# A change to a kernel

A Trainium2 kernel in raw Bass. Each change is traced through the code before it is run; then its result is given, and at the end why.

## The inputs

The reference program's inputs, by name, type and shape:

~~~text
L0_attn_a_x: float32 [16, 512, 128]
L0_attn_a_Wqk: float32 [128, 256]
L0_attn_a_bqk: float32 [256]
L0_attn_a_Wv: float32 [128, 128]
L0_attn_a_bv: float32 [128]
L0_attn_a_Wn: float32 [128, 16]
L0_attn_a_bn: float32 [16]
L0_attn_a_Wo: float32 [128, 128]
L0_attn_a_bo: float32 [128]
L0_attn_b_wq: float32 [128, 128]
L0_attn_b_bq: float32 [128]
L0_attn_b_wk: float32 [128, 128]
L0_attn_b_bk: float32 [128]
L0_attn_b_wv: float32 [128, 128]
L0_attn_b_bv: float32 [128]
L0_attn_b_wo: float32 [128, 128]
L0_attn_b_bo: float32 [128]
L0_ffn_router_w: float32 [128, 16]
L0_ffn_gate_w: float32 [16, 128, 128]
L0_ffn_up_w: float32 [16, 128, 128]
L0_ffn_down_w: float32 [16, 128, 128]
~~~

## The kernel

This version passes the check below. Parts that the changes do not touch are left out, as marked.

~~~python
from contextlib import ExitStack
import concourse.bass as bass
from concourse import mybir
F32 = mybir.dt.float32
BF16 = mybir.dt.bfloat16
I32 = mybir.dt.int32
U32 = mybir.dt.uint32
ALU = mybir.AluOpType
ACT = mybir.ActivationFunctionType
AX = mybir.AxisListType
P = 128
D = 128
H = 16
DH = D // H
GH = 4
NG = H // GH
E = 16
K = 2
B = 16
SEQ = 512
TB = SEQ // P
T = B * SEQ
NT = T // P
CAP = -(-T * K * 5 // (E * 4))
UT = 2
UR = UT * P
SPAN = K * CAP + UR
UNITS = 80
GU = 2
GT = GU * UT
GROUPS = UNITS // GU
NX = 4
assert UNITS >= T * K // UR + E - 1 and GROUPS % NX == 0
DUMMY = E * SPAN
UNSENT = DUMMY + UR
ZROW = UNITS * UR
TOPU = 6
# ... lines 38 to 43 stand in the diff
EPS = 1e-5
SCALE = float(DH) ** -0.5
CALLS = B + 3
LNMAX = -(-K * CAP // UR)
def build(nc, w, out):
    ctx = ExitStack()
    with ctx:
        def sb(name, shape, dt=F32):
            return ctx.enter_context(nc.sbuf_tensor(name, shape, dt))
        def pb(name):
            return ctx.enter_context(nc.psum_tensor(name, [P, 512], F32))
        def sem(name):
            return ctx.enter_context(nc.semaphore(name))
        disp = nc.dram_tensor("disp", [DUMMY + UR, D], F32).ap()
        ybuf = nc.dram_tensor("ybuf", [ZROW + P, D], F32).ap()
        qparts = [nc.dram_tensor(f"qparts{h}", [3, P, SEQ], BF16).ap() for h in range(2)]
        kparts = [nc.dram_tensor(f"kparts{h}", [3, P, SEQ], BF16).ap() for h in range(2)]
        xs = sb("xs", [P, NT, D])
        sent = sb("sent", [P, NT * K])
        expt = sb("expt", [P, NT * K])
        slots = sb("slots", [P, NT * K], I32)
        wts = sb("wts", [P, NT * K])
        gu_w = sb("gu_w", [P, E, 2 * D])
        dn_w = sb("dn_w", [P, E, D])
        rt_w = sb("rt_w", [P, E])
        a_wq = sb("a_wq", [P, D])
        a_wk = sb("a_wk", [P, D])
        a_wkv = sb("a_wkv", [P, 2 * D])
        a_wn = sb("a_wn", [P, E])
        a_wnr = sb("a_wnr", [P, D])
        a_wo = sb("a_wo", [P, D])
        b_wq = sb("b_wq", [P, D])
        b_wk = sb("b_wk", [P, D])
        b_wqv = sb("b_wqv", [P, 2 * D])
        b_wo = sb("b_wo", [P, D])
        cols = sb("cols", [P, 6])
        a_kvb = sb("a_kvb", [P, 2 * D])
        b_qvb = sb("b_qvb", [P, 2 * D])
        a_bo = sb("a_bo", [P, D])
        b_bo = sb("b_bo", [P, D])
        ident = sb("ident", [P, P])
        ones = sb("ones", [P, P])
        zeros = sb("zeros", [P, UT * D])
        onesb = sb("onesb", [P, P], BF16)
        before = sb("before", [P, P], BF16)
        causal = sb("causal", [P, P])
        block8 = sb("block8", [P, P])
# ... lines 91 to 214 left out
        bank = [pb(f"bank{i}") for i in range(2)] + [pair[i // 2][:, i % 2, :] for i in range(2 * RING)]
        names = ("w_in w_in2 stacks_zero vm_zero consts0 consts1 consts2 consts3 ms0 ms1 wnr x_in0 x_in1 bias_added " + " ".join(f"{k}_{n}" for k in ("att", "ffn") for n in "xn_ready tp_done xT_ready".split()) + " stats moments rs rstd_ready "
                 ""
                 "x1_ready logits_done lmax_done lsub_done lexp_done lsum_done linv_done top_done topi_done topf_done oneh_done "
                 "rank_done rkoh_done rk_done ohnew_done ohsum_done keep_done sbase_done soff_done sval_done sgo_done slots_ready "
# ... lines 220 to 233 left out
        def settle(eng):
            eng.sem_inc(s["settled"], 1)
        AHEAD = 16
        def each_batch(eng, body):
# ... lines 238 to 242 left out
            body(B - 2, B // 2 - 1, 0, fetch=False)
            body(B - 1, B // 2 - 1, 1, next=False, fetch=False)
        @block.sync
        def _(sp):
            for h in range(2):
                sp.sem_inc(s[f"y_out{h}"], AHEAD)
# ... lines 249 to 261 left out
            def stacks(n, i, h):
# ... lines 263 to 266 left out
                for m, (cq, ck) in enumerate(PRODUCTS):
                    rows = slice(m * DH, (m + 1) * DH)
                    for stack, parts, c in ((stackq, qparts, cq), (stackk, kparts, ck)):
                        sp.dma_start(stack[h][rows, :, :], parts[h][c].rearrange("(d h) t -> d h t", h=H)).then_inc(
# ... lines 271 to 297 left out
            def experts(layer):
# ... lines 299 to 333 left out
                sp.sem_inc(s["stored_all"], 1)
# ... lines 335 to 344 left out
        def _(pool):
            pool.sem_inc(s["xnf_free"], 2)
# ... lines 347 to 387 left out
            def send(g, i, h):
# ... lines 389 to 397 left out
                pool.sem_inc(s["xnf_free"], 1)
            def fetch(g, h):
                pool.wait_ge(s["slg_ready"], g + 1)
                settle(pool)
                for j in range(TB * K):
                    pool.indirect_dma_start(
                        out=yg[h][:, j, :], out_offset=None, in_=ybuf,
                        in_offset=bass.IndirectOffsetOnAxis(ap=slg[h][:, j:j + 1], axis=0),
                    ).then_inc(s[f"got{h}"], 16)
            def fetched(i, h):
                pool.wait_ge(s[f"got{h}"], (i + 1) * 16 * TB * K)
                pool.sem_inc(s["fetched"], 1)
            def add_bias(b, g, row):
                pool.wait_ge(s["att_xn_ready"], g + 1)
                settle(pool)
                xb = xs[:, tiles_of(b), :]
                pool.tensor_tensor(xb, xb, row[:, :].unsqueeze(1).to_broadcast([P, TB, D]), ALU.add).then_inc(s["bias_added"], 1)
            pool.wait_ge(s["w_in"], 16 * 13)
            def rests(n, k, q):
                pool.wait_ge(s["first_parts"], n + 1)
                settle(pool)
                pool.tensor_tensor(restq[:, :], qTs[q][:, :], part[0][:, 0, :], ALU.subtract)
                pool.tensor_tensor(restk[:, :], kTs[k][:, :], part[1][:, 0, :], ALU.subtract).then_inc(s["rest_ready"], 1)
                pool.wait_ge(s["second_parts"], n + 1)
                settle(pool)
                pool.tensor_tensor(part[0][:, 2, :], restq[:, :], part[0][:, 1, :], ALU.subtract)
                pool.tensor_tensor(part[1][:, 2, :], restk[:, :], part[1][:, 1, :], ALU.subtract).then_inc(s["third_parts"], 1)
            def masked_v(b, h, c, first=False):
                pool.wait_ge(s["tok_ready"], 2 * b + 2)
                if not first:
                    pool.wait_ge(s["pv_done"], (b - 1) * UA + GH * (c + 1))
                settle(pool)
                dst = vm[:, c, :].rearrange("p (j x) -> p j x", x=VSTEP)[:, :, 0:D].rearrange(
                    "p j (g y) -> p j g y", y=GH * DH)[:, :, :, 0:DH]
                src = toks[h][:, c, D:2 * D].rearrange("p (g j d) -> p j g d", g=NG, j=GH)
                pool.tensor_copy(dst, src).then_inc(s["vm_ready"], 1)
            def attention_a(b, u, h, last=True, next=True, fetch=True):
                if last:
                    add_bias(b - 1, b - 1, a_bo)
                if next:
                    rests(b + 1, 0, 1 - h)
                    for c in range(TB - 1):
                        masked_v(b + 1, 1 - h, c)
                if last:
                    send(b - 1, u + h - 1, 1 - h)
                if next:
                    masked_v(b + 1, 1 - h, TB - 1)
            rests(0, 0, 0)
            pool.wait_ge(s["vm_zero"], 1)
            for c in range(TB):
                masked_v(0, 0, c, True)
            each_batch(pool, attention_a)
            add_bias(B - 1, B - 1, a_bo)
            send(B - 1, B // 2 - 1, 1)
# ... lines 452 to 461 stand in the diff
                settle(pool)
                pool.tensor_scalar(sel[:, :], tokrow[:, :], idc[:, 0:1], None, ALU.is_equal).then_inc(s["selrow_done"], 1)
            def body(b, u, h, last=True, next=True, fetch_=True):
                if last:
                    add_bias(b - 1, b - 1 + B, b_bo)
                if fetch_:
                    fetch(b + 2, h)
                if last:
                    selected_rows(b - 1)
                if next:
                    rests(b + 1 + B, 1 - h, 0)
                if fetch_:
                    fetched(u + 1, h)
                if last:
                    send(b - 1 + B, u + h - 1 + B // 2, 1 - h)
            rests(B, 0, 0)
            each_batch(pool, lambda b, u, h, last=True, next=True, fetch=True: body(b, u, h, last, next, fetch))
            add_bias(B - 1, 2 * B - 1, b_bo)
            selected_rows(B - 1)
            send(2 * B - 1, B - 1, 1)
            pool.wait_ge(s["stored_all"], 2)
            fetch(B, 0)
            with pool.Fori(0, B // 2 - 1) as i:
                for h in range(2):
                    fetch(2 * i + h + 1 + B, 1 - h)
                    fetched(i + B // 2, h)
            fetch(2 * B - 1, 1)
            for h in range(2):
                fetched(B - 1, h)
        @block.scalar
        def _(act):
            act.sem_inc(s["hidT_ready"], 1)
            act.wait_ge(s["w_in"], 16 * 13)
            act.activation(a_wnr[:, :].rearrange("p (d h) -> p d h", h=H),
                           a_wn[:, :].unsqueeze(1).to_broadcast([P, DH, H]), ACT.Copy).then_inc(s["wnr"], 1)
            act.activation(cols[:, 2:3], cols[:, 5:6], ACT.Copy, scale=-1.0).then_inc(s["wnr"], 1)
            act.wait_ge(s["wnr"], 2)
            def turned(n, kind, dst, src=bank[0]):
                act.wait_ge(s[kind + "_tp_done"], n + 1)
                act.activation(dst[:, :], src[:, :], ACT.Copy).then_inc(s[kind + "_xT_ready"], 1)
            def apply_norm(b, n, dst, kind, q, call):
                act.wait_ge(s["rstd_ready"], call + 1)
                if kind == "ffn":
                    act.wait_ge(s["xnf_free"], n + 1)
                for j in range(TB):
                    at = q * TB + j
                    last = act.activation(dst[:, j, :], xs[:, b * TB + j, :], ACT.Identity, bias=nmr[:, at:at + 1],
# ... lines 509 to 528 left out
            def context_a(b):
                act.wait_ge(s["pv_done"], b * UA + UA)
                act.activation(ctxT[:, :], bank[1][:, :], ACT.Copy).then_inc(s["ctxT_ready"], 1)
            def attention_a(b, u, h, last=True, next=True, fetch=True):
# ... lines 533 to 536 left out
                if fetch:
# ... lines 538 to 560 left out
                def hT(g, h):
                    act.wait_ge(s["hid_tp"], g + 1 + base)
                    act.activation(hidT[h][:, :, :].rearrange("p j d -> p (j d)"), bank[1][:, :], ACT.Copy).then_inc(s["hidT_ready"], 1)
                xT(0, 0)
                silu(0, 0)
                xT(1, 1)
                silu(1, 1)
                xT(2, 0)
                hT(0, 0)
                with act.Fori(1, GROUPS // 2 - 1) as i:
                    for h in range(2):
                        silu(2 * i + h, h)
                        xT(2 * i + h + 1, 1 - h)
                        hT(2 * i + h - 1, 1 - h)
                silu(GROUPS - 2, 0)
                xT(GROUPS - 1, 1)
                hT(GROUPS - 3, 1)
                silu(GROUPS - 1, 1)
                hT(GROUPS - 2, 0)
                hT(GROUPS - 1, 1)
            experts(0)
            act.wait_ge(s["w_in2"], 16 * 13)
            def first_parts(n, k):
                act.wait_ge(s["bproj_done"], 2 * n + 1)
                act.activation(qT[:, :], bank[0][:, :], ACT.Identity, bias=cols[:, 3:4])
                act.activation(part[0][:, 0, :], bank[0][:, :], ACT.Identity, bias=cols[:, 3:4]).then_inc(s["q_parts"], 1)
                act.wait_ge(s["bproj_done"], 2 * n + 2)
                act.activation(kTs[k][:, :], bank[0][:, :], ACT.Identity, bias=cols[:, 4:5])
                act.activation(part[1][:, 0, :], bank[0][:, :], ACT.Identity, bias=cols[:, 4:5]).then_inc(s["first_parts"], 1)
            def selected_exp(b):
                act.wait_ge(s["aneg_done"], b + 1)
                act.activation(aexp[:, :], bank[1][:, :], ACT.Exp, bias=aneg[:, 0:1], scale=SCALE,
                               accum_out=asum[:, 0:1]).then_inc(s["aexp_done"], 1)
            def largest(b):
                act.wait_ge(s["mT_done"], b + 1)
                act.activation(mT[:, :], bank[0][0:H, :], ACT.Copy, scale=SCALE).then_inc(s["mTs_done"], 1)
            def turned_exp(b):
                act.wait_ge(s["aeT_done"], b + 1)
                act.activation(aexpT[:, :], bank[1][:, :], ACT.Copy).then_inc(s["aeT_ready"], 1)
            def finish(b):
                turned(b + B, "ffn", xfT)
                route_exp(b + B)
            def body(b, u, h, last=True, next=True, fetch=True):
                if last:
                    largest(b - 1)
                if next:
                    turned(b + 1 + B, "att", xnT)
# ... lines 608 to 617 stand in the diff
                if last:
                    finish(b - 1)
            apply_norm(0, B, xna, "att", 0, CALLS)
            turned(B, "att", xnT)
            first_parts(0, 0)
            second_parts(B)
            apply_norm(1, B + 1, xna, "att", 0, CALLS + 1)
            each_batch(act, body)
            largest(B - 1)
            selected_exp(B - 1)
            turned_exp(B - 1)
            apply_norm(B - 1, 2 * B - 1, xnf[1], "ffn", 0, B + 2 + CALLS)
            finish(B - 1)
            experts(1)
# ... lines 632 to 637 stand in the diff
            dve.wait_ge(s["consts2"], 1)
            dve.tensor_reduce(headof[:, :], headpos[:, :, :], AX.X, ALU.add)
            dve.tensor_reduce(inhead[:, :], block8[:, :].rearrange("p (g j d) -> p j g d", g=NG, j=GH)[:, :, :, 0],
                              AX.X, ALU.add).then_inc(s["consts3"], 1)
            def row_stats(call, batches):
                settle(dve)
                for q, b in enumerate(batches):
                    for j in range(TB):
                        last = dve.bn_stats(st[:, q * TB + j, :], xs[:, b * TB + j, :])
                last.then_inc(s["stats"], 1)
            def row_moments(call, W):
                dve.wait_ge(s["stats"], call + 1)
                settle(dve)
                for j in range(W):
                    last = dve.bn_aggr(mv[:, j, :], st[:, j, :])
                last.then_inc(s["moments"], 1)
                dve.wait_ge(s["moments"], call + 1)
                dve.tensor_scalar(lnv[:, 0:W], mv[:, 0:W, 1], EPS, None, ALU.add).then_inc(s["rs"], 1)
                dve.tensor_scalar(lnh[:, 0:W], mv[:, 0:W, 1], EPS, -0.5, ALU.add, ALU.mult)
                dve.wait_ge(s["rs"], call * 11 + 1)
                dve.tensor_scalar(lny[0][:, 0:W].bitcast(I32), lnv[:, 0:W].bitcast(I32), -0.5, float(0x5f3759df),
                                  ALU.mult, ALU.add).then_inc(s["rs"], 1)
            def newton(call, W, steps):
                for r in steps:
                    y, z = lny[r % 2], (lny[1 - r % 2] if r < 2 else rstd)
                    dve.wait_ge(s["rs"], call * 11 + 2 + 3 * r)
                    dve.tensor_tensor(lnt[:, 0:W], y[:, 0:W], y[:, 0:W], ALU.mult).then_inc(s["rs"], 1)
                    dve.wait_ge(s["rs"], call * 11 + 3 + 3 * r)
                    dve.tensor_tensor(lnu[:, 0:W], lnt[:, 0:W], lnh[:, 0:W], ALU.mult).then_inc(s["rs"], 1)
                    dve.wait_ge(s["rs"], call * 11 + 4 + 3 * r)
                    dve.scalar_tensor_tensor(out=z[:, 0:W], in0=lnu[:, 0:W], scalar=1.5, in1=y[:, 0:W],
                                             op0=ALU.add, op1=ALU.mult).then_inc(s["rs"], 1)
            def row_shift(call, W):
                dve.wait_ge(s["rs"], call * 11 + 11)
                dve.scalar_tensor_tensor(out=nmr[:, 0:W], in0=mv[:, 0:W, 0], scalar=-1.0, in1=rstd[:, 0:W],
                                         op0=ALU.mult, op1=ALU.mult).then_inc(s["rstd_ready"], 1)
            def norm(call, *batches, parts=range(5)):
                W = len(batches) * TB
                if 0 in parts:
                    row_stats(call, batches)
                if 1 in parts:
                    row_moments(call, W)
                if 2 in parts:
                    newton(call, W, (0,))
                if 3 in parts:
                    newton(call, W, (1,))
                if 4 in parts:
                    newton(call, W, (2,))
                    row_shift(call, W)
            def route_max(g, at):
                lg = at[:, 0:TB * E].rearrange("p (t e) -> p t e", e=E)
                dve.wait_ge(s["logits_done"], g + 1)
                dve.tensor_reduce(lmax[:, :], lg, AX.X, ALU.max).then_inc(s["lmax_done"], 1)
                dve.wait_ge(s["lmax_done"], g + 1)
                dve.tensor_tensor(lsub[:, :, :], lg, lmax[:, :].unsqueeze(2).to_broadcast([P, TB, E]),
                                  ALU.subtract).then_inc(s["lsub_done"], 1)
            def route_top(g):
                dve.wait_ge(s["lexp_done"], g + 1)
                settle(dve)
                for j in range(TB):
                    last = dve.max(top8[:, j, :], lexp[:, j, :])
                last.then_inc(s["top_done"], 1)
                dve.tensor_reduce(lsum[:, :], lexp[:, :, :], AX.X, ALU.add).then_inc(s["lsum_done"], 1)
                dve.wait_ge(s["top_done"], g + 1)
                settle(dve)
                for j in range(TB):
                    last = dve.max_index(top8i[:, j, :], top8[:, j, :], lexp[:, j, :])
                last.then_inc(s["topi_done"], 1)
                dve.wait_ge(s["lsum_done"], g + 1)
                dve.reciprocal(linv[:, :], lsum[:, :]).then_inc(s["linv_done"], 1)
                dve.wait_ge(s["topi_done"], g + 1)
                dve.tensor_copy(topf[:, :, :], top8i[:, :, 0:K]).then_inc(s["topf_done"], 1)
                dve.wait_ge(s["linv_done"], g + 1)
                dve.tensor_tensor(topw[:, :, :], top8[:, :, 0:K], linv[:, :].unsqueeze(2).to_broadcast([P, TB, K]), ALU.mult)
                dve.wait_ge(s["topf_done"], g + 1)
                for k in range(K):
                    last = dve.tensor_tensor(oneh[:, :, k, :], eiota[:, :].unsqueeze(1).to_broadcast([P, TB, E]),
                                             topf[:, :, k:k + 1].to_broadcast([P, TB, E]), ALU.is_equal)
                last.then_inc(s["oneh_done"], 1)
                dve.wait_ge(s["oneh_done"], g + 1)
                dve.tensor_reduce(ohnew[:, :], oneh[:, :, :, :].rearrange("p t k e -> p (k e) t"), AX.X,
                                  ALU.add).then_inc(s["ohnew_done"], 1)
                dve.tensor_scalar(sbase[:, :, :], topf[:, :, :], float(SPAN), None, ALU.mult).then_inc(s["sbase_done"], 1)
            def route_rows(b, g, h, at):
                dve.wait_ge(s["rank_done"], g + 1)
                dve.tensor_tensor(rkoh[:, :, :], at[:, P:2 * P].rearrange("p (t e) -> p t e", e=E),
                                  oneh[:, :, :, :].rearrange("p t k e -> p (t k) e"), ALU.mult).then_inc(s["rkoh_done"], 1)
                dve.wait_ge(s["ohnew_done"], g + 1)
# ... lines 726 to 732 stand in the diff
                dve.wait_ge(s["soff_done"], g + 1)
                dve.scalar_tensor_tensor(out=sval[:, :, :], in0=sbase[:, :, :], scalar=float(-UNSENT), in1=soff[:, :, :],
                                         op0=ALU.add, op1=ALU.add).then_inc(s["sval_done"], 1)
                dve.tensor_tensor(wts[:, bass.ds(b * TB * K, TB * K)].rearrange("p (t k) -> p t k", k=K),
                                  topw[:, :, :], keep[:, :, :], ALU.mult)
                dve.wait_ge(s["sval_done"], g + 1)
                dve.tensor_tensor(sgo[:, :, :], sval[:, :, :], kbase[:, :, :], ALU.add).then_inc(s["sgo_done"], 1)
                dve.wait_ge(s["sgo_done"], g + 1)
                dve.tensor_tensor(soff[:, :, :], sgo[:, :, :], keep[:, :, :], ALU.mult).then_inc(s["keep_done"], 1)
                dve.wait_ge(s["keep_done"], g + 1)
                dve.tensor_scalar(sli[h][:, :].rearrange("p (t k) -> p t k", k=K), soff[:, :, :], float(UNSENT), None,
                                  ALU.add).then_inc(s["slots_ready"], 1)
                dve.tensor_copy(expt[:, bass.ds(b * TB * K, TB * K)].rearrange("p (t k) -> p t k", k=K), topf[:, :, :])
                dve.tensor_scalar(sent[:, bass.ds(b * TB * K, TB * K)].rearrange("p (t k) -> p t k", k=K),
                                  soff[:, :, :], float(UNSENT), None, ALU.add).then_inc(s["w_ready"], 1)
            dve.wait_ge(s["w_in"], 16 * 13)
            def scaled_q(b, h):
                dve.wait_ge(s["einv_ready"], b + 1)
                dve.wait_ge(s["q_done"], b + 1)
                dve.scalar_tensor_tensor(out=qTs[h][:, :], in0=bank[0][:, :], scalar=cols[:, 0:1], in1=einv[:, :],
                                         op0=ALU.add, op1=ALU.mult).then_inc(s["qT_ready"], 1)
            def k_and_v(b, h, half):
                dve.wait_ge(s["kv_done"], 2 * b + half + 1)
                dve.tensor_tensor(toks[h][:, 2 * half:2 * half + 2, :], bank[3][:, :].rearrange("p (t n) -> p t n", t=2),
                                  a_kvb[:, :].unsqueeze(1).to_broadcast([P, 2, 2 * D]), ALU.add).then_inc(s["tok_ready"], 1)
            def masked_scores(b, n, first):
                if not (first and n < 4):
                    dve.wait_ge(s["pv_done"], b * UA + n - 3)
                dve.wait_ge(s["sc_done"], b * UA + n + 1)
                dve.tensor_tensor(pT[n % 4][:, :, :], bank[4 + n % 4].rearrange("p (j t) -> p j t", j=GH),
                                  causal[:, :].unsqueeze(1).to_broadcast([P, GH, P]), ALU.mult).then_inc(s["pT_ready"], 1)
            def masked_state(b, c):
                dve.wait_ge(s["state_done"], b * (TB - 1) + c + 1)
                dve.tensor_tensor(stm[c % 2][:, :].rearrange("p (h d) -> p h d", h=H),
                                  bank[2][:, 0:D].rearrange("p (h d) -> p h d", h=H),
                                  headof[:, :].unsqueeze(2).to_broadcast([P, H, DH]), ALU.mult).then_inc(s["stm_ready"], 1)
            def residual_a(b):
                dve.wait_ge(s["bias_added"], b + 1)
                dve.wait_ge(s["o_done"], b + 1)
                xb = xs[:, tiles_of(b), :]
                dve.tensor_tensor(xb, xb, bank[0][:, :].rearrange("p (t d) -> p t d", t=TB), ALU.add).then_inc(s["x1_ready"], 1)
                dve.wait_ge(s["x1_ready"], b + 1)
            def attention_a(b, u, h, last=True, next=True, fetch=True):
                for n in range(UA):
                    masked_scores(b, n, not last)
                    if n % NG == 2 and n // NG < TB - 1:
                        masked_state(b, n // NG)
                    if next and n == 2:
                        scaled_q(b + 1, 1 - h)
                    if last and n == 4:
# ... lines 783 to 800 stand in the diff
            scaled_q(0, 0)
            for half in range(2):
                k_and_v(0, 0, half)
            dve.wait_ge(s["x_in1"], 16)
            norm(1, 1)
            each_batch(dve, attention_a)
            b = B - 1
            residual_a(b)
            norm(B + 2, b)
            route_max(b, bank[0])
            route_top(b)
            route_rows(b, b, 1, bank[0])
            def tables(layer):
                n = [layer * 17]
                def link(ins):
                    n[0] += 1
                    ins.then_inc(s["tb"], 1)
                    dve.wait_ge(s["tb"], n[0])
                def wide(t):
                    return t[:, :]
                tc = unitcol[:, 0:1].to_broadcast([P, E])
                dve.wait_ge(s["counts_done"], layer + 1)
                link(dve.tensor_scalar(cnt[:, :, :], bank[1][:, 0:K * E].rearrange("p (k e) -> p k e", k=K),
                                       float(CAP), None, ALU.min))
                dve.tensor_tensor(tailf[:, :], ebase[:, :], cnt[:, 1, :], ALU.add)
                link(dve.tensor_tensor(ntok[:, :], cnt[:, 0, :], cnt[:, 1, :], ALU.add))
                link(dve.tensor_tensor(over[:, :, :], ntok[:, :].unsqueeze(2).to_broadcast([P, E, LNMAX]),
                                       mstep[:, :].unsqueeze(1).to_broadcast([P, E, LNMAX]), ALU.is_gt))
                link(dve.tensor_reduce(ntile[:, :], over[:, :, :], AX.X, ALU.add))
                link(dve.tensor_tensor_scan(tend[:, :], ones[:, 0:E], ntile[:, :], 0.0, ALU.mult, ALU.add))
                link(dve.tensor_tensor(tstart[:, :], tend[:, :], ntile[:, :], ALU.subtract))
                dve.tensor_tensor(past[:, :], tc, wide(tend), ALU.is_ge)
                dve.tensor_tensor(reached[:, :], tc, wide(tstart), ALU.is_ge)
                link(dve.scalar_tensor_tensor(out=rowof[:, :], in0=tstart[:, :], scalar=float(-UR), in1=ebase[:, :],
                                              op0=ALU.mult, op1=ALU.add))
                dve.tensor_tensor(here[:, :], reached[:, :], past[:, :], ALU.subtract)
                dve.tensor_reduce(texp[:, :], past[:, :], AX.X, ALU.add)
                link(dve.tensor_tensor(rowof[:, :], rowof[:, :], cnt[:, 0, :], ALU.subtract))
                dve.tensor_reduce(hsum[:, :], here[:, :], AX.X, ALU.add)
                dve.tensor_scalar(texpc[:, :], texp[:, :], float(E - 1), None, ALU.min)
                dve.tensor_scalar(tlin[:, :], unitcol[:, :], float(UR), float(-DUMMY), ALU.mult, ALU.add)
                link(dve.tensor_tensor(toff[:, :], here[:, :], wide(rowof), ALU.mult))
                dve.tensor_reduce(toffs[:, :], toff[:, :], AX.X, ALU.add)
                link(dve.tensor_tensor(tlin2[:, :], tlin[:, :], hsum[:, :], ALU.mult))
                link(dve.scalar_tensor_tensor(out=trow[:, :], in0=tlin2[:, :], scalar=float(DUMMY), in1=toffs[:, :],
                                              op0=ALU.add, op1=ALU.add))
                dve.tensor_copy(tails[0:1, :], tailf[0:1, :]).then_inc(s["tables"], 1)
# ... lines 848 to 952 left out
            def body(b, u, h, last=True, next=True, fetch=True):
                for n in range(PAIRS):
                    largest(b, h, n)
                    if fetch and n == 0:
# ... lines 957 to 971 left out
                    if fetch and n == 18:
# ... lines 973 to 975 left out
                    if fetch and n == 19:
# ... lines 977 to 979 left out
                    if fetch and n == 20:
                        dve.wait_ge(s["combined"], b + 3)
                    if 20 <= n < 24:
                        norm(b + 2 + CALLS, *([b - 1] if last else []), *([b + 2] if fetch else []),
                             parts=((0,), (1,), (2,), (3, 4))[n - 20])
# ... lines 985 to 994 left out
            norm(CALLS, 0)
# ... lines 996 to 1000 left out
            norm(CALLS + 1, 1)
# ... lines 1002 to 1005 left out
            selected_q(b)
            selected_max(b)
            context(b)
            context_out(b)
            residual(b)
            norm(B + 2 + CALLS, b)
            route_max(b + B, bank[1])
            route_top(b + B)
            route_rows(b, b + B, 1, bank[1])
            tables(1)
            experts(1)
            dve.wait_ge(s["w_ready"], 2 * B)
            indices(0, 0)
            with dve.Fori(0, B // 2 - 1) as i:
                for h in range(2):
                    indices(2 * i + h + 1, 1 - h)
                    add_first(2 * i + h, h, 2 * i + h + B)
                    add_second(2 * i + h, h, 2 * i + h + B)
            indices(B - 1, 1)
            for h in range(2):
                add_first(B - 2 + h, h, 2 * B - 2 + h)
                add_second(B - 2 + h, h, 2 * B - 2 + h)
        @block.tensor
        def _(pe):
            def turn(n, kind, src, dst=bank[0]):
                pe.wait_ge(s[kind + "_xn_ready"], n + 1)
                for j in range(TB):
                    last = pe.transpose(dst[:, j * P:(j + 1) * P], src[:, j, :], ident[:, :])
                last.then_inc(s[kind + "_tp_done"], 1)
            def logits(g, lg):
                pe.wait_ge(s["ffn_xT_ready"], g + 1)
                for j in range(TB):
                    last = pe.matmul(lg[:, j * E:(j + 1) * E], xfT[:, j * P:(j + 1) * P], rt_w[:, :], start=True, stop=True)
                last.then_inc(s["logits_done"], 1)
            def ranks(g, lg):
                pe.wait_ge(s["oneh_done"], g + 1)
                KE = K * E
                rk = lg[:, P:2 * P]
                pe.matmul(rk.rearrange("p (t n) -> p t n", n=KE), onesb[:, :],
                          ohsum[:, :].unsqueeze(1).to_broadcast([P, TB, KE]), start=True, stop=False)
                for j in range(TB - 1):
                    pe.matmul(lg[:, P + (j + 1) * KE:2 * P].rearrange("p (t n) -> p t n", n=KE), onesb[:, :],
                              oneh[:, j, :, :].rearrange("p k e -> p (k e)").unsqueeze(1).to_broadcast([P, TB - 1 - j, KE]),
                              start=False, stop=False)
                pe.matmul(rk, before[:, :], oneh[:, :, :, :].rearrange("p t k e -> p (t k e)"), start=False,
                          stop=True).then_inc(s["rank_done"], 1)
            pe.wait_ge(s["consts3"], 1)
# ... lines 1053 to 1061 stand in the diff
                pe.matmul(bank[3][:, :], a_wk[:, :], xnT[:, :], start=True, stop=True).then_inc(s["k_done"], 1)
            def project_kv(b, half):
                if half:
                    pe.wait_ge(s["tok_ready"], 2 * b + 1)
                else:
                    pe.wait_ge(s["kT_ready"], b + 1)
                for j in range(2):
                    t = 2 * half + j
                    last = pe.matmul(bank[3][:, j * 2 * D:(j + 1) * 2 * D], xnT[:, t * P:(t + 1) * P], a_wkv[:, :],
                                     start=True, stop=True)
                last.then_inc(s["kv_done"], 1)
            def scores_a(b, h, n, first):
                c, g = n // NG, n % NG
                if not (first and n < 4):
                    pe.wait_ge(s["pT_ready"], b * UA + n - 3)
                for j in range(GH):
                    last = pe.matmul(bank[4 + n % 4][:, j * P:(j + 1) * P], stackk[h][:, GH * g + j, c * P:(c + 1) * P],
                                     stackq[h][:, GH * g + j, c * P:(c + 1) * P], start=True, stop=True)
                last.then_inc(s["sc_done"], 1)
            def state(b, h, c):
                if c:
                    pe.wait_ge(s["stm_ready"], b * (TB - 1) + c)
                else:
                    pe.wait_ge(s["tok_ready"], 2 * b + 2)
                pe.matmul(bank[2][:, 0:D], toks[h][:, c, 0:D], toks[h][:, c, D:2 * D], start=(c == 0), stop=True,
                          skip_group_check=True).then_inc(s["state_done"], 1)
            def values(b, h, n):
                c, g = n // NG, n % NG
                if g == 0 and c:
                    pe.wait_ge(s["stm_ready"], b * (TB - 1) + c)
                    pe.matmul(bank[1][:, c * P:(c + 1) * P], stm[(c - 1) % 2][:, :], qTs[h][:, c * P:(c + 1) * P],
                              start=True, stop=False, skip_group_check=True)
                pe.wait_ge(s["pT_ready"], b * UA + n + 1)
                pe.wait_ge(s["vm_ready"], b * TB + c + 1)
                for j in range(GH):
                    last = pe.matmul(bank[1][32 * g:32 * g + 32, c * P:(c + 1) * P],
                                     vm[:, c, j * P + 32 * g:j * P + 32 * g + 32], pT[n % 4][:, j, :],
                                     start=(c == 0 and j == 0), stop=(j == GH - 1), skip_group_check=True)
                last.then_inc(s["pv_done"], 1)
            def out_a(b):
                pe.wait_ge(s["ctxT_ready"], b + 1)
                for j in range(TB):
                    last = pe.matmul(bank[0][:, j * D:(j + 1) * D], ctxT[:, j * P:(j + 1) * P], a_wo[:, :], start=True, stop=True)
                last.then_inc(s["o_done"], 1)
            def attention_a(b, u, h, last=True, next=True, fetch=True):
                pe.wait_ge(s[f"stack_in{h}"], (u + 1) * 32 * len(PRODUCTS))
                for n in range(UA):
                    scores_a(b, h, n, not last)
# ... lines 1110 to 1122 stand in the diff
                        if next:
                            pe.wait_ge(s["qT_ready"], b + 2)
                        out_a(b - 1)
                    if next and n == 5:
# ... lines 1127 to 1142 stand in the diff
            each_batch(pe, attention_a)
            b = B - 1
            out_a(b)
            turn(b, "ffn", xnf[1])
            logits(b, bank[0])
            ranks(b, bank[0])
            def tables(layer):
                pe.wait_ge(s["ohsum_done"], B * (layer + 1))
                pe.matmul(bank[1][:, 0:K * E], onesb[:, :], ohsum[:, :], start=True, stop=True).then_inc(s["counts_done"], 1)
                pe.wait_ge(s["tb"], 17 * layer + 11)
                for n, src in enumerate((trow, texpc)):
                    last = pe.matmul(bank[1][0:1, n * UNITS:(n + 1) * UNITS], src[:, 0:1], ident[:, 0:UNITS], start=True, stop=True)
                last.then_inc(s["table_done"], 1)
            def experts(layer):
                base = layer * GROUPS
                pe.wait_ge(s["tables"], 2 * (layer + 1))
                pe.wait_ge(s["w_in2"], 16 * 13)
                def turn_x(g, r, i):
                    pe.wait_ge(s[f"xe_in{r}"], (i + 1 + layer * (GROUPS // NX)) * 16 * GU)
                    for j in range(GT):
                        last = pe.transpose(bank[0][:, j * P:(j + 1) * P], xe[r][:, j, :], ident[:, :])
                    last.then_inc(s["xe_tp"], 1)
                def experts_of(g):
                    return [pe.value_load(table[0:1, bass.ds(g * GU + u + UNITS, 1)], min_val=0, max_val=E - 1) for u in range(GU)]
                def gate_up(g, h, ex):
                    pe.wait_ge(s["xeT_ready"], g + 1 + base)
                    for j in range(GT):
                        last = pe.matmul(bank[3 + 2 * h + j // 2][:, j % 2 * 2 * D:(j % 2 + 1) * 2 * D], xeT[h][:, j, :],
                                         gu_w[:, bass.ds(ex[j // UT], 1), :].rearrange("p a n -> p (a n)"), start=True, stop=True)
                    last.then_inc(s["gu_done"], 1)
                def turn_h(g, h):
                    pe.wait_ge(s["hid_done"], g + 1 + base)
                    pe.wait_ge(s["hidT_ready"], g + base + 1)
                    for j in range(GT):
                        last = pe.transpose(bank[1][:, j * P:(j + 1) * P], hid[h][:, j, :], ident[:, :])
                    last.then_inc(s["hid_tp"], 1)
                def down(g, h, ex):
                    pe.wait_ge(s["hidT_ready"], g + 2 + base)
                    pe.wait_ge(s["y_ready"], g + base + 1)
                    for j in range(GT):
                        last = pe.matmul(bank[7][:, j * D:(j + 1) * D], hidT[h][:, j, :],
                                         dn_w[:, bass.ds(ex[j // UT], 1), :].rearrange("p a n -> p (a n)"), start=True, stop=True)
                    last.then_inc(s["y_done"], 1)
                def stage(g, r, i, known, edge=None):
                    h = r % 2
                    ex = experts_of(g)
                    if edge is None or edge >= 2:
# ... lines 1190 to 1230 left out
            def scores(b, h, n, first):
# ... lines 1232 to 1234 left out
                elif not first:
# ... lines 1236 to 1278 left out
            def body(b, u, h, last=True, next=True, fetch=True):
# ... lines 1280 to 1365 left out
~~~

## The check

Each version is built for the chip and then run in the instruction-level simulator with its race detector on. The run must end, and the outputs must be finite and agree with the reference within bounds. A version can fail by a data race, a semaphore race, a deadlock, NaN or inf, wrong values, a read of memory that it has not written, or a refusal by the build. The simulator fills memory that was never written with NaN and refuses most reads of bytes that still belong to an earlier tile.

## Change 1, to the kernel above

~~~diff
--- before.py
+++ after.py
@@ -38,6 +38,7 @@
 PRODUCTS = ((0, 0), (0, 1), (0, 2), (1, 0), (1, 1), (1, 2), (2, 0), (2, 1))
 STACK = DH * len(PRODUCTS)
 UA = TB * NG
+LAG = 3
 RING = 3
 PAIRS = TB * H // 2
 SLOTU = 8
@@ -452,10 +453,10 @@
             pool.wait_ge(s["w_in2"], 16 * 13)
             pool.wait_ge(s["stored_all"], 1)
             fetch(0, 0)
+            fetch(1, 1)
             fetched(0, 0)
             pool.memset(stackk[1][STACK:P, :, :], 0.0)
             pool.memset(stackq[1][STACK:P, :, :], 0.0).then_inc(s["zeroed_q"], 1)
-            fetch(1, 1)
             fetched(0, 1)
             def selected_rows(b):
                 pool.wait_ge(s["idc_done"], b + 1)
@@ -608,10 +609,10 @@
                     first_parts(b + 1, 1 - h)
                 if last:
                     selected_exp(b - 1)
+                    turned_exp(b - 1)
                 if next:
                     second_parts(b + 1 + B)
                 if last:
-                    turned_exp(b - 1)
                     apply_norm(b - 1, b - 1 + B, xnf[1 - h], "ffn", 0, b + 2 + CALLS)
                 if fetch:
                     apply_norm(b + 2, b + 2 + B, xna, "att", int(last), b + 2 + CALLS)
@@ -632,6 +633,7 @@
         @block.vector
         def _(dve):
             dve.sem_inc(s["y_ready"], 1)
+            dve.sem_inc(s["rk_done"], 1)
             for t in (*stackq, *stackk):
                 last = dve.memset(t[STACK:P, :, :], 0.0)
             last.then_inc(s["stacks_zero"], 1)
@@ -726,7 +728,7 @@
                 dve.tensor_tensor(ohsum[:, :], ohsum[:, :], ohnew[:, :], ALU.add).then_inc(s["ohsum_done"], 1)
                 dve.wait_ge(s["rkoh_done"], g + 1)
                 dve.tensor_reduce(rank[:, :, :].rearrange("p t k -> p (t k)"), rkoh[:, :, :], AX.X, ALU.add).then_inc(s["rk_done"], 1)
-                dve.wait_ge(s["rk_done"], g + 1)
+                dve.wait_ge(s["rk_done"], g + 2)
                 dve.tensor_scalar(keep[:, :, :], rank[:, :, :], float(CAP), None, ALU.is_lt)
                 dve.tensor_tensor(soff[:, :, :], rank[:, :, :], ksign[:, :, :], ALU.mult).then_inc(s["soff_done"], 1)
                 dve.wait_ge(s["sbase_done"], g + 1)
@@ -783,18 +785,17 @@
                         residual_a(b - 1)
                     if fetch and n == 4:
                         dve.wait_ge(s[f"x_in{h}"], 16 * (u + 2))
-                    if 4 <= n < 8:
-                        norm(b + 2, *([b - 1] if last else []), *([b + 2] if fetch else []),
-                             parts=((0,), (1,), (2,), (3, 4))[n - 4])
+                    if 4 <= n < 9:
+                        norm(b + 2, *([b - 1] if last else []), *([b + 2] if fetch else []), parts=(n - 4,))
                     if next and n == 6:
                         k_and_v(b + 1, 1 - h, 0)
                     if next and n == 10:
                         k_and_v(b + 1, 1 - h, 1)
-                    if last and n == 11:
+                    if last and n == 12:
                         route_max(b - 1, bank[0])
-                    if last and n == 12:
+                    if last and n == 13:
                         route_top(b - 1)
-                    if last and n == 14:
+                    if last and n == 15:
                         route_rows(b - 1, b - 1, 1 - h, bank[0])
             dve.wait_ge(s["x_in0"], 16)
             norm(0, 0)
@@ -1053,9 +1054,11 @@
             pe.wait_ge(s["wnr"], 1)
             pe.wait_ge(s["w_in"], 16 * 13)
             pe.wait_ge(s["stacks_zero"], 1)
-            def project_nq(b):
+            def project_nq(b, first=False):
                 pe.wait_ge(s["att_xT_ready"], b + 1)
                 pe.matmul(bank[3][:, :], a_wnr[:, :], xnT[:, :], start=True, stop=True).then_inc(s["n_done"], 1)
+                if not first:
+                    pe.wait_ge(s["rk_done"], b - 1)
                 pe.matmul(bank[0][:, :], a_wq[:, :], xnT[:, :], start=True, stop=True).then_inc(s["q_done"], 1)
             def project_k(b):
                 pe.wait_ge(s["einv_ready"], b + 1)
@@ -1110,13 +1113,13 @@
                     if next and n == 0:
                         turn(b + 1, "att", xna, bank[3])
                     if next and n == 1:
-                        project_nq(b + 1)
+                        project_nq(b + 1, not last)
                     if next and n == 2:
                         project_k(b + 1)
-                    if n == 2 and last:
+                    if n == LAG and last:
                         pe.wait_ge(s["ctxT_ready"], b)
-                    if n >= 2:
-                        values(b, h, n - 2)
+                    if n >= LAG:
+                        values(b, h, n - LAG)
                     if n % NG == 1 and n // NG < TB - 1:
                         state(b, h, n // NG)
                     if last and n == 3:
@@ -1127,16 +1130,16 @@
                         project_kv(b + 1, 0)
                     if next and n == 8:
                         project_kv(b + 1, 1)
-                    if last and n == 9:
+                    if last and n == 11:
                         turn(b - 1, "ffn", xnf[1 - h])
-                    if last and n == 10:
+                    if last and n == 12:
                         logits(b - 1, bank[0])
-                    if last and n == 14:
+                    if last and n == 15:
                         ranks(b - 1, bank[0])
-                values(b, h, UA - 2)
-                values(b, h, UA - 1)
+                for n in range(UA - LAG, UA):
+                    values(b, h, n)
             turn(0, "att", xna, bank[3])
-            project_nq(0)
+            project_nq(0, True)
             project_k(0)
             for half in range(2):
                 project_kv(0, half)
~~~

### Trace

1. Hunks in order.
 - `LAG = 3` is new.
 - Pool, layer 2: `fetch(1, 1)` moves ahead of `fetched(0, 0)` and two memsets (`yg`, `got1`).
 - ACT, layer 2: `turned_exp(b - 1)` moves ahead of `second_parts` (`bank[1]`, `aexpT`).
 - DVE: one initial increment of `rk_done`; the wait in `route_rows` becomes `g + 2`.
 - DVE `attention_a`: norm parts spread over n = 4..8; `route_max`/`route_top`/`route_rows` move from 11/12/14 to 12/13/15 (`bank[0]`).
 - PE: `project_nq` gains a wait on `rk_done` before its write of `bank[0]`.
 - PE `attention_a`: `values` lags by 3; `turn` ffn, `logits`, `ranks` move from 9/10/14 to 11/12/15; the tail does three `values`.

2. Does the pT ring of four hold with lag 3? `masked_scores` n waits `pv_done >= b*UA + n - 3`, so values n-4 is done. PE issues values n-4 at its iteration n-1. For n=4, values 0 is issued at iteration 3. For n=15, values 11 is issued at iteration 14. `scores_a` n waits `pT_ready` n-3, which is masked_scores n-4. There is no cycle and no early overwrite.

3. `bank[1]` between batches: `if n == LAG and last: pe.wait_ge(s["ctxT_ready"], b)` still stands just before `values(b, h, 0)`. The wait moved with the write.

4. `stm` has two buffers. values 12 reads `stm[0]` at iteration 15. The next write of `stm[0]` is masked_state(0) of batch b+1 at n=2, after a wait for `pv_done >= (b+1)*UA - 1`, so 15 values of batch b are complete. The same wait covers `scaled_q` writing `qTs`. In the middle, masked_state(2) at n=10 follows `pv_done` 7 of the batch, which covers values 4. These are safe.

5. Norm: parts 0..4 now come singly. `rs` receives 2 increments in part 1 and 3 in each of parts 2, 3 and 4, so 11 in all, as `call * 11 + 11` wants. The result arrives at n=8. Could PE stall before it? PE iteration 8 has `project_kv(b+1, 1)`, waiting for `tok_ready` from DVE n=6. That is earlier, so there is no cycle.

6. Routing order: `logits` is issued at PE 12 after values 9, which needs pT 10. DVE `route_max` at n=12 waits for it. `route_top` at 13 leads to `oneh_done`; PE `ranks` at 15 waits for it after values 12. DVE `route_rows` at 15 waits `rank_done`, and PE has issued `ranks` without needing anything from DVE after masked_scores 15. It runs through. Part of ACT's order is left out.

7. `rk_done` counts: after the initial 1, route g brings it to g+2, and DVE waits g+2. PE `project_nq(b + 1, ...)` waits `(b+1)-1 = b`. At b=1 that is 1, met by the initial increment. At b=2 it is 2, route 0, which ran in batch 1. At b=14 it is 14, route 12. All increments come from one queue, in sequence. The value gate means `rkoh` has finished reading `bank[0]`, because the reduce waited `rkoh_done`. Batch 0 passes `first=True`, with no route before it.

8. Why was that wait needed? `rkoh` reads `at[:, P:2 * P]`, `bank[0]`, inside `route_rows`. Formerly `route_rows` at n=14 preceded masked_scores 15 on DVE, and PE's values 15 waited for that masked_scores' `pT_ready`. Now the order is masked_scores 15, then `route_rows`. So `pT_ready` of n=15 no longer proves the read. Every later PE write of `bank[0]` must be rechecked.

9. Batch 15 has no next, so `project_nq` is absent. Its first `bank[0]` write is `out_a(14)` at n=3. Before it, `values(15, h, 0)` waits `pT_ready >= 15*16 + 1`, masked_scores 0 of batch 15. DVE issues that after `route_rows(13)` with its explicit wait on `rkoh_done`. That write is ordered.

10. After `each_batch(pe, attention_a)` comes `out_a(b)` with b=15. PE's sequence is ranks(14) at n=15, values 13, 14, 15, then `pe.wait_ge(s["ctxT_ready"], 16)` and four matmuls over all of `bank[0]`. values 15 waits `pT_ready >= 256`, the increment of masked_scores(15, 15). On DVE that instruction comes before `route_rows(14, ...)`. `ctxT_ready` 16 comes from `context_a(15)`, which waits only `pv_done >= 256`.

11. Is DVE's `rkoh` read ordered before that write through another path? DVE waits `rank_done >= 15`, then does `tensor_tensor(rkoh, at[:, P:2P], ...)`. Its later increments are `rkoh_done`, `ohsum_done`, `rk_done`, `slots_ready`, `w_ready`. PE waits for none of them before `out_a(15)`. `rk_done` is waited on only in `project_nq`, last called as `project_nq(15)` in batch 14. `ohsum_done` is waited on later, in `tables`. The printed ACT chain through `context_a` has no such wait; ACT lines 538 to 560 are left out, but `route_exp` precedes `oneh_done` in the data flow and so cannot supply it. pool's `send(14)` follows slots_ready, but the `vm_ready` values for batch 15 were made in the previous pool body.

12. So matmul j=1 of `out_a(15)` writes columns 128..255 of `bank[0]`, exactly those read by `rkoh` for batch 14, with nothing ordering the two. The Trainium skill's PSUM page also says that TensorE writing and VectorE reading one bank and quadrant at once is a collision, and that the guard must be by bank. In time the DVE read would likely come first, since three groups of values and an ACT copy lie between, so numbers may well be right. A race detector looks at ordering.

13. Remaining places. Pool `fetch(1, 1)` earlier: it writes `yg[1]` and waits `slg_ready >= 2`; DVE's preamble lines for the indices are left out, and this queue increments `got1` separately from `got0`. ACT `turned_exp` earlier waits `aeT_done`, produced from `aexp` of the preceding `selected_exp`; PE's order in layer 2 is left out. Neither shows a printed fault.

14. Forecast: the steady loop received a replacement wait, but the epilogue `out_a(B - 1)` did not. An unordered PSUM access on `bank[0]` at the end of layer 1's attention exists on every schedule and is met before anything in layer 2. A data race is expected; the remaining doubt is a hidden ACT wait.

Verdict before the run: it fails with a data race (chance of passing: 12 in 100).

### Result

The version failed with a data race.

~~~text
PsumBankConflict: PSUM bank conflict (core 0): PE WRITE(bank0) and the earlier DVE READ(bank0) both use PSUM bank 6, partitions 0-31, and nothing orders them: the earlier instruction is DVE instruction #1294 and engine PE is only synchronized with DVE instructions through #1293.
Prior Instruction I-4889 : DVE TensorTensor wait:S[rank_done]>=15 out=[dt.float32@rkoh_set:[[128, 128], [1, 128]]] in=[dt.float32@bank0_set+128:[[512, 128], [1, 128]], dt.bfloat16@oneh_set:[[128, 128], [1, 128]]] op=AluOpType.mult  update:S[rkoh_done]++1
Current Instruction I-8715 :  PE Matmult wait:S[ctxT_ready]>=16 out=[dt.float32@bank0_set:[[512, 128], [1, 128]]] in=[dt.float32@a_wo_set:[[128, 128], [1, 128]], dt.float32@ctxT_set:[[512, 128], [1, 128]]] start_tensor_calc=True stop_tensor_calc=True tile_size=(128, 128) tile_position=(0, 0) 
~~~

## Trying a fix

Steps 10 to 12 found this: PE's Matmult after `ctxT_ready` >= 16 is `out_a(B - 1)`, and DVE #1294, after `rank_done` >= 15, is the `rkoh` read of route 14. The epilogue needs `rk_done` >= 16, route 14's count.

~~~diff
--- before.py
+++ after.py
@@ -1146,4 +1146,5 @@
             each_batch(pe, attention_a)
             b = B - 1
+            pe.wait_ge(s["rk_done"], B)
             out_a(b)
             turn(b, "ffn", xnf[1])
~~~

Route 14 brings `rk_done` to 16 only after its reduce has waited on `rkoh_done`, so the bank read is finished before `out_a(15)`. `ranks(14)` is already issued, hence no cycle, and route 15's increment needs PE work after the wait. The remaining risk lies in layer 2, where the moved `fetch(1, 1)` and `turned_exp` meet lines left out and were not reached as evidence by this failure. Chance of passing: 84 in 100.

The patched version passed the check.

The run confirms that `pe.wait_ge(s["rk_done"], B)` cures the fault and exposes no second one; the patched version was not run on a chip. The wait asks for slightly more than the read: `out_a(15)` now also waits for route 14's reduce, where `rkoh_done` >= 15 would cover the read alone. No printed line shows another place to mend. The layer 2 moves passed with the rest, but no run tested them alone.

## Why change 1 failed

The deciding rule is that PSUM is guarded by bank and quadrant; it stands on the Trainium skill's PSUM page, which calls an overlap in time a hardware error with wrong data. Before the change, `values` 15's wait for masked_scores 15 also covered the read. Whether a chip would overlap is open. Twelve matmuls and an ACT copy lie between `ranks(14)` and the write, but the read also comes after masked_scores 15 on DVE, and from there only the four matmuls of `values` 15 and that copy must precede the write. The read likely ends first (not run).

The trace in hindsight. The forecast was right, by the real cause. Steps 8, 10 and 11 decided it. In step 11, "Its later increments are" is followed by five names; `route_rows` also increments `soff_done`, `sval_done`, `sgo_done` and `keep_done`. No printed PE line waits for these, so the finding stands. Step 12 picked matmul j=1, columns 128..255; the reported write has no column offset, so it fits j=0, columns 0..127, disjoint from the read and caught by bank, the rule step 12 also gave. The message settles the doubt about hidden ACT waits: none gave the order. Step 13 rested on left-out lines, and the patched version passed with those layer 2 moves.

To carry over. When a PSUM read moves behind the instruction whose semaphore used to vouch for it, recheck every later writer of that bank, including the epilogue after the loop, where a replacement wait placed in a helper that the epilogue does not call is never reached.
